# A change to a kernel

A Trainium2 kernel in raw Bass. Each change is traced through the code before it is run; then its result is given, and at the end why.

## The inputs

From the reference program:

~~~python
kernel_name = 'mk_perceiver_d1_seqx_r2_6ea839'
~~~

The reference program's inputs, by name, type and shape:

~~~text
x: float32 [1, 512, 512]
ctx_1024: float32 [1, 8192, 512]
L0_xattn_Wq: float32 [512, 512]
L0_xattn_Wk: float32 [512, 512]
L0_xattn_Wv: float32 [512, 512]
L0_xattn_gru_wi: float32 [1536, 512]
L0_xattn_gru_wh: float32 [1536, 512]
L0_xattn_gru_bi: float32 [1536]
L0_xattn_gru_bh: float32 [1536]
L0_xattn_slot_norm_w: float32 [512]
L0_xattn_input_norm_w: float32 [512]
L0_attn_w_qkv: float32 [1536, 512]
L0_attn_w_out: float32 [512, 512]
L0_attn_q_norm_w: float32 [32]
L0_attn_k_norm_w: float32 [32]
L0_ffn_proj_w: float32 [6, 512]
L0_ffn_anchors: float32 [6, 6]
L0_ffn_routing_temp: float32 []
L0_ffn_w1: float32 [6, 512, 256]
L0_ffn_w2: float32 [6, 256, 512]
~~~

## The kernel

This version passes the check below. Parts that the changes do not touch are left out, as marked.

~~~python
from contextlib import ExitStack
import numpy as np
import concourse.bass as bass
from concourse import mybir
F32 = mybir.dt.float32
F16 = mybir.dt.float16
BF16 = mybir.dt.bfloat16
ALU = mybir.AluOpType
ACT = mybir.ActivationFunctionType
AX = mybir.AxisListType
P = 128
D = 512
C = D // P
K = 512
TT = K // P
# ... lines 16 to 20 left out
H = 16
HD = D // H
HG = H // 4
# ... lines 24 to 29 left out
SCALE = float(D) ** -0.5
ATT_SCALE = float(HD) ** -0.5
S_X = 2.0 ** 10
# ... lines 33 to 48 left out
SIN = COS + TT * HD
IDENT = SIN + TT * HD
# ... lines 51 to 56 left out
S_V = 2.0 ** -14
S_R = 2.0 ** 12
PCOLS = 1280
P_AT = (0, 512, 1024, 896)
S_ROWS = (3, 2, 0, 1)
S_AT = {3: (0, 0), 2: (1, 0), 0: (1, 384), 1: (2, 0)}
P_BLOCKS = ((0,), (1, 3, 2))
P_SPAN = ((0, 512), (512, 1280))
def slot_kernel(nc, x, ctx, wq, wk, wv, wi_t, wh_u, win_b, small, half, wqkv_t, wout_t, w1_t, w2,
                proj_t, out):
    stack = ExitStack()
    with stack:
        def sb(name, shape, dt=F32):
            return stack.enter_context(nc.sbuf_tensor(name, shape, dt))
        def sem(name):
            return stack.enter_context(nc.semaphore(name))
        pt_dram = nc.dram_tensor("pt_scratch", (NT, P, 2 * C * P), F16, kind="Internal").ap()
        wu_dram = nc.dram_tensor("weight_units", (UNITS, P, 2 * C * P), F16, kind="Internal").ap()
        pn = sb("pn", [P, NT * 2 * D], F16)
        pt = sb("pt", [P, RING, 2, C, P], F16)
        cx = sb("cx", [P, RING, D])
        wr = sb("wr", [P, WRING, 2, C, P], F16)
        h32 = sb("h32", [P, C, K])
        hs = sb("hs", [P, 2, C, K], F16)
        qu = sb("qu", [P, 2, C, K], F16)
        ea = sb("ea", [P, 4, K])
        ah = sb("ah", [P, 2, 2, K], F16)
        acc = sb("acc", [P, K])
        diag = sb("diag", [P, TT, P])
        rb = sb("rb", [P, K])
# ... lines 87 to 89 left out
        ones = sb("ones", [P, P])
        st = sb("st", [P, 128])
        pj = sb("pj", [P, C * NE])
        ident = sm[:, IDENT:IDENT + P]
        ident16, zeros16 = hf[:, 0:P], hf[:, P:2 * P]
        identb, maskb = bm[:, 0:P], bm[:, P:2 * P]
        def pn_tile(t, part):
            return pn[:, bass.ds(t * (2 * D) + part * D, D)]
        def pn_w(t, part, c):
            return pn[:, bass.ds(t * (2 * D) + part * D + c * P, P)]
        pn32 = pn[:, :].bitcast(F32)
        def region(at, n):
            return pn32[:, at:at + n]
        base = NT * D
        GU = C * P
        W3 = 3 * NE
        pick = ea[:, 2:4].rearrange("p a k -> p (a k)").bitcast(F16)[0:W3, 0:NE * P].rearrange("p (e k) -> p e k", e=NE)
        def take(n):
            nonlocal base
            base -= n
            return region(base, n)
        w_all = take(GATE_UNITS * GU).rearrange("p (a g c e) -> p a g c e", a=C, g=6, c=C)
        w_units = w_all.rearrange("p a g c e -> p (a g c e)")
        wiT = take(C * 3 * D).rearrange("p (c e) -> p c e", c=C)
        wv_s = take(C * D).rearrange("p (c e) -> p c e", c=C)
        wq_s = take(C * D).rearrange("p (c e) -> p c e", c=C)
        wk_s = take(C * D).rearrange("p (c e) -> p c e", c=C)
        wqk = take(C * D).rearrange("p (c e) -> p c e", c=C)
        winb = take(D)
        x_s = take(TT * D).rearrange("p (t d) -> p t d", t=TT)
        assert base >= 4 * D
        TAIL_UNITS = 10 * C
# ... lines 122 to 131 stand in the diff
        assert TAIL_W + 6 * TT * D <= NT * D
        xh = [b.rearrange("p t d -> p (t d)").bitcast(F16).rearrange("p (a c t) -> p a c t", a=2, c=C) for b in (xnT, q_n)]
        qa = (cx[:, :, :].rearrange("p a d -> p (a d)").bitcast(F16).rearrange("p (h t) -> p h t", t=K),
              pt[:, :, :, :, :].rearrange("p s a c e -> p (s a c e)").rearrange("p (h t) -> p h t", t=K))
        ka = region(TAIL_W + 3 * TT * D, 2 * TT * D).bitcast(F16).rearrange("p (h t) -> p h t", t=K)
# ... lines 137 to 143 stand in the diff
        rope_t = wr[:, :, :, :, :].bitcast(F32).rearrange("p s a c k -> p (s a c k)")[:, 0:7 * D].rearrange("p (s d) -> p s d", s=7)
        banks = stack.enter_context(nc.psum_tensor("banks", [P, 8 * 512], F32))
        ps_all = banks[:, :]
        ps = [ps_all[:, i * 512:(i + 1) * 512] for i in range(8)]
        U = ps[0:4]
        SC = ps[4:6]
        RED, BC = ps[7], ps[7]
        QB = (ps[4], ps[5], ps[6], ps[0])
        slot_squares = (acc[:, :], rb[:, :], diag[:, :, :].rearrange("p a b -> p (a b)"), ea[:, 3])
        consts_in = sem("consts_in")
        x_in, wqk_in, wqk_rest_in, wh_in = (sem(n) for n in ("x_in", "wqk_in", "wqk_rest_in", "wh_in"))
        wi_in = [sem(f"wi_in{i}") for i in range(3)]
        ones_set = sem("ones_set")
        vec = sem("vec_step")
        pool_pow = sem("pool_pow")
        ln_stats = sem("ln_stats")
        x_normed = sem("x_normed")
        x_turned = sem("x_turned")
        slots_copied = sem("slots_copied")
        slots_high, slots_low = sem("slots_high"), sem("slots_low")
        wqk_mm, wqk_kept, wqk_sq = sem("wqk_mm"), sem("wqk_kept"), sem("wqk_sq")
        g_mm, g_kept = sem("g_mm"), sem("g_kept")
        gate_sq = sem("gate_sq")
        norm_sum = sem("norm_sum")
        norm_in = sem("norm_in")
        sq_summed = sem("sq_summed")
        scales_set = sem("scales_set")
        unit_high, unit_low = sem("unit_high"), sem("unit_low")
        unit_stored = [sem(f"unit_stored{i}") for i in range(WRING)]
        unit_in = [sem(f"unit_in{i}") for i in range(WRING)]
        unit_used = sem("unit_used")
# ... lines 175 to 197 left out
        PASSES = ((0, 3, 0), (3, 6, 1), (6, 9, 2), (9, 10, 3))
        def tail_src(k, g, j):
            if k == 2:
                return w2[bass.ds((g - 6) * (C * P) + j * P, P), :]
            w, first = ((wqkv_t, 0), (w1_t, 3), (None, 6), (wout_t, 9))[k]
            return w[j * P:(j + 1) * P, bass.ds((g - first) * D, D)] if k < 3 else w[j * P:(j + 1) * P, :]
        TAIL_SET = 5
        SWAP = (2, 6)
        HW32 = (rope_t[:, 4], rope_t[:, 5])
        qkv_mm = sem("qkv_mm")
        rope_sq, head_rms, qk_set = sem("rope_sq"), sem("head_rms"), sem("qk_set")
        head_r = sem("head_r")
        s_mm, s_max, m_set, m_turned, m_kept = (
            sem(n) for n in ("s_mm", "s_max", "m_set", "m_turned", "m_kept"))
        st_mm, e_set, pv_mm, att_set, att_high, att_low = (
            sem(n) for n in ("st_mm", "e_set", "pv_mm", "att_set", "att_high", "att_low"))
        qk_raw = sem("qk_raw_used")
        qk_kept_up = sem("qk_kept_up")
        aw_step, aw_pow = sem("aw_step"), sem("aw_pow")
        qk3_high, qk3_low, qk_turned, qk_kept = (sem(n) for n in ("qk3_high", "qk3_low", "qk_turned", "qk_kept"))
        v_set_act, v_set_dve, tail_set = (sem(n) for n in ("v_set_act", "v_set_dve", "tail_set"))
        o_mm = sem("o_mm")
        z_mm, router_exps, l_sub, w_set, w_turned, wT_kept = (
            sem(n) for n in ("z_mm", "router_exps", "l_sub", "w_set", "w_turned", "wT_kept"))
        h_mm, h_act, wb_mm, hw_set, y_mm = (sem(n) for n in ("h_mm", "h_act", "wb_mm", "hw_set", "y_mm"))
        LEAD_T = 3
        LEAD_S = RING
        pickers_set = sem("pickers_set")
        xh_high, xh_low = sem("xh_high"), sem("xh_low")
        x32_set, hw_high, hw_low = sem("x32_set"), sem("hw_high"), sem("hw_low")
# ... lines 228 to 233 stand in the diff
        qm = junk[:, :].rearrange("p (s i d) -> p s i d", s=4, i=TT)
        slot_stats = diag[:, 0, 0:2 * TT * 6].rearrange("p (i k s) -> p i k s", i=TT, k=2)
        rb16 = rb[0:W3, 0:K // 2].bitcast(F16)
        w3 = acc[:, 0:TT * W3 // 2].bitcast(F16).rearrange("p (t e) -> p t e", t=TT)
        tab = rb[:, :].rearrange("p (w t d) -> p w t d", w=4, t=TT)
        gb = sb("gb", [P, 3 * C])
        qk_rot = sem("qk_rot")
        def GB(a):
            return (ps[6], ps[4], ps[5], ps[7]) if a % 2 == 0 else ps[0:4]
        H_BANK = [(ps[4], ps[5], ps[1], ps[2])[q] if q < 4 else ps[4 + q % 2] for q in range(12)]
        O_BANK = (ps[4], ps[5], ps[6], ps[3])
        T_BANK = (ps[4:8], (ps[0], ps[1], ps[2], ps[7]))
        GELU = (ea[:, 0], ea[:, 1], qu_flat.bitcast(F32)[:, 0:K], qu_flat.bitcast(F32)[:, K:2 * K])
# ... lines 247 to 255 stand in the diff
            return (to[0:96, :, i * P:(i + 1) * P],
                    ps[4 + 2 * (n % 2) + half][0:96, :].bitcast(F16).rearrange("p (h t) -> p h t", t=P))
        def qa_rows(h, rows):
            return qa[h // 8][rows, h % 8]
        block = stack.enter_context(nc.Block())
        def iterations(eng, body):
            for it in range(ITERS):
                body(it, it == 0)
        def tiles(eng, body, first=0, last=NG):
            if first == last:
                return
            with eng.Fori(first, last) as g:
                for j in range(RING):
                    body(g, j)
        def ahead(g, j, k):
            return g + (j + k) // RING, (j + k) % RING
        def gate_unit(g, j):
            return w_units[:, bass.ds((g * GATE_LANES + j) * GU, GU)]
        def is_first(g):
            return isinstance(g, int) and g == 0
        @block.sync
        def _(sp):
            for half_in, h in ((wqk_in, slice(0, C // 2)), (wqk_rest_in, slice(C // 2, C))):
                for dst, src in ((wq_s, wq), (wk_s, wk)):
                    sp.dma_start(dst[:, h], src.rearrange("(c p) e -> p c e", p=P)[:, h]).then_inc(half_in, 16)
            sp.dma_start(sm[:, :], small).then_inc(consts_in, 16)
            sp.dma_start(hf[:, :], half).then_inc(consts_in, 16)
            sp.dma_start(winb, win_b).then_inc(consts_in, 16)
            sp.dma_start(pj[:, :], proj_t).then_inc(consts_in, 16)
            sp.dma_start(wv_s, wv.rearrange("(c p) e -> p c e", p=P)).then_inc(wi_in[0], 16)
            for gt in range(3):
                if gt == 2:
                    sp.dma_start(x_s, x[0].rearrange("(t p) d -> p t d", p=P)).then_inc(x_in, 16)
                e = slice(gt * D, (gt + 1) * D)
# ... lines 290 to 293 left out
            def load_ctx(g, j):
                sp.dma_start(cx[:, j, :], ctx_v[:, bass.ds((g * RING + j) * D, D)]).then_inc(cx_in[j], 16)
# ... lines 296 to 309 left out
            def turn_tile(g, j):
# ... lines 311 to 315 left out
                sp.dma_start_transpose(pt[:, j].rearrange("p a c e -> p (a c) e"), pn[:, bass.ds((g * RING + j) * (2 * D), 2 * D)])                    .then_inc(pt_in[j], 16)
# ... lines 317 to 350 left out
            for w in range(2):
                sp.dma_start(aw[:, w * HD:(w + 1) * HD],
                             small[0:HD, QW + w:QW + w + 1].rearrange("d w -> w d").to_broadcast([P, HD]),
# ... lines 354 to 384 left out
        def _(pool):
            pool.memset(ones[:, :], 1.0).then_inc(ones_set, 1)
# ... lines 387 to 444 left out
                pool.memset(ka[96:P, 4 * n:4 * n + 4], S_MAX).then_inc(tail_set, 1)
            pool.wait_ge(tail_set, 4)
            pool.memset(junk[:, :], 0.0).then_inc(tail_set, 1)
            pool.wait_ge(tail_set, TAIL_SET)
            def row_powers(n):
                for i in range(TT):
                    pool.wait_ge(ln_stats, n + i + 1)
                    power(st[:, 8 + i:9 + i], st[:, 12 + i:13 + i], 1, pool_pow)
            row_powers(1)
            def head_add(n):
                pool.wait_ge(qk_raw, n + 1)
                rot = rope_t[:, n % 2]
                pool.tensor_tensor(rot, rot, rope_t[:, SWAP[n % 2]], ALU.add).then_inc(qk_rot, 1)
            def head_scale(n):
                o = (n % 2) * 64
                pool.wait_ge(qk_rot, n + 1)
                pool.wait_ge(head_r, n + 1)
                rot = rope_t[:, n % 2].rearrange("p (h d) -> p h d", h=H)
                pool.tensor_tensor(rot, rot, rope_t[:, 5, o + 32:o + 32 + H].unsqueeze(2).to_broadcast([P, H, HD]), ALU.mult)\
                    .then_inc(qk_set, 1)
            def head_low(n):
                pool.wait_ge(qk_set, n + 1)
                pool.wait_ge(qk3_high, n + 1)
                at = 1 if n < TT else 2
                pool.tensor_tensor(qk3[n % 2][:, :, at], rope_t[:, n % 2].rearrange("p (h d) -> p h d", h=H),
                                   qk3[n % 2][:, :, 0], ALU.subtract).then_inc(qk3_low, 1)
            for n in range(2 * TT):
                if n == 0:
                    head_add(0)
                head_scale(n)
# ... lines 475 to 480 stand in the diff
                pool.wait_ge(s_max, 4 * h + 4)
                pool.tensor_scalar(scaled, nm, 1 / S_MAX, None, ALU.mult).then_inc(m_scaled, 1)
                pool.wait_ge(m_scaled, h + 1)
                pool.tensor_copy(qm[:, h % 4, :, 0], scaled).then_inc(m_high, 1)
                pool.wait_ge(m_high, h + 1)
                pool.tensor_tensor(qm[:, h % 4, :, 1], scaled, qm[:, h % 4, :, 0], ALU.subtract).then_inc(m_set, 1)
            def att_rest(g):
                pool.wait_ge(att_high, g + 1)
                pool.tensor_tensor(att_t[:, g, :, 1], att32[g % 2].rearrange("p (i t) -> p i t", i=TT), att_t[:, g, :, 0],
                                   ALU.subtract).then_inc(att_low, 1)
            for h in range(H):
                set_m(h)
                if h >= 8 and h % 4 == 0:
                    att_rest(h // 4 - 2)
            att_rest(HG - 2)
            row_powers(1 + TT)
        @block.scalar
        def _(act):
            def split_high(dst, src, scale, done):
                act.activation(dst, src, ACT.Copy, scale=scale).then_inc(done, 1)
            def square_slots(c):
                act.activation(slot_squares[c], h32[:, c], ACT.Square).then_inc(slot_sq, 1)
            act.wait_ge(consts_in, 64)
            act.wait_ge(wqk_kept, C)
            act.activation(ea[:, :, :], wqk, ACT.Square, accum_out=st[:, 20:21]).then_inc(wqk_sq, 1)
            def put_slots():
                for c in range(C):
                    act.wait_ge(x_turned, c + 1)
                    act.activation(h32[:, c], ps[c][:, :], ACT.Copy).then_inc(slots_copied, 1)
                    act.wait_ge(slots_copied, c + 1)
                    split_high(hs[:, 0, c], h32[:, c], S_X, slots_high)
                    if c < C - 1:
                        square_slots(c)
            for n in range(3 * C):
# ... lines 515 to 518 left out
                act.activation(w_all[:, :, G_PLACE[gt], c, :], ps[4 + n % 4][:, :].rearrange("p (a e) -> p a e", a=C),
                               ACT.Copy, scale=sm[:, WIN + c:WIN + c + 1]).then_inc(g_kept, 1)
# ... lines 521 to 537 left out
            def gate_high(g, j):
# ... lines 539 to 542 left out
                act.activation(wr[:, QK_UNITS + j, 0].rearrange("p c e -> p (c e)"), gate_unit(g, j), ACT.Copy,
                               scale=st[:, 26:27]).then_inc(unit_high, 1)
            def iteration(it, first):
# ... lines 546 to 557 left out
                def unit_half(g, j):
# ... lines 559 to 561 left out
                    act.activation(pn_tile(n, 0), cx[:, j, :], ACT.Copy, scale=aw[:, 92 + k:93 + k]).then_inc(part_high, 1)
                def square(g, j):
                    act.wait_ge(cx_in[j], 16 * g + 16)
                    act.activation(junk[:, :], cx[:, j, :], ACT.Square, scale=D ** -0.5 / S_X, accum_out=st[:, 40 + j:41 + j]).then_inc(cx_sq, 1)
                def soft(g, j):
                    act.wait_ge(nmaxed, it * NT + g * RING + j + 1)
                    act.activation(ea[:, j % 2], SC[j % 2][:, :], ACT.Exp, bias=st[:, 80 + j % 2:81 + j % 2],
                                   scale=st[:, 25:26], accum_out=st[:, 84 + j % 2:85 + j % 2]).then_inc(exped, 1)
                def high(g, j):
                    act.wait_ge(attn_set, it * NT + g * RING + j + 1)
                    act.activation(ah[:, j % 2, 0], ea[:, j % 2], ACT.Copy, scale=st[:, 92 + j % 2:93 + j % 2]).then_inc(attn_high, 1)
# ... lines 573 to 615 left out
                def high_slots(c):
                    split_high(hs[:, 0, c], h32[:, c], S_X, slots_high)
                for a in range(C):
# ... lines 619 to 626 left out
                    act.activation(ea[:, 0], A[0][:, :], ACT.Tanh, bias=gb[:, a:a + 1],
                                   scale=st[:, 27:28]).then_inc(tanh_r, 1)
# ... lines 629 to 638 left out
                    act.activation(ea[:, 1], A[1][:, :], ACT.Tanh, bias=gb[:, C + a:C + a + 1],
                                   scale=st[:, 27:28]).then_inc(tanh_z, 1)
# ... lines 641 to 644 left out
            def high_x(n, i):
                act.wait_ge(xn_turned, TT * n + i + 1)
                act.activation(xh[n][:, 0, :, i * P:(i + 1) * P], T_BANK[n][i].rearrange("p (c t) -> p c t", c=C), ACT.Copy,
                               scale=S_X).then_inc(xh_high, 1)
            for i in range(TT):
                high_x(0, i)
            def head_squares(n):
                act.wait_ge(qkv_mm, n + 1)
                act.activation(rope_t[:, 3 + n % 2], ps[n % 4][:, :], ACT.Square).then_inc(rope_sq, 1)
            def head_high(n):
                act.wait_ge(qk_set, n + 1)
                if n >= 2:
                    act.wait_ge(qk_turned, n - 1)
                src = rope_t[:, n % 2].rearrange("p (h d) -> p h d", h=H).unsqueeze(2).to_broadcast([P, H, 2, HD])
                to = qk3[n % 2][:, :, 0:3:2] if n < TT else qk3[n % 2][:, :, 0:2]
                act.activation(to, src, ACT.Copy).then_inc(qk3_high, 1)
            def keep_qk(n):
                act.wait_ge(qk_turned, n + 1)
                act.activation(*qk_halves(n, 1), ACT.Copy).then_inc(qk_kept_up, 1)
            act.wait_ge(aw_step, 3)
            head_squares(0)
            for n in range(2 * TT):
                act.wait_ge(head_sum, n + 1)
                if n >= 2:
                    act.wait_ge(head_r, n - 1)
                o = (n % 2) * 64
                act.activation(rope_t[:, 5, o + 16:o + 16 + H], rope_t[:, 5, o:o + H], ACT.Sqrt, scale=1 / HD,
                               bias=st[:, 78:79]).then_inc(head_rms, 1)
                if n + 1 < 2 * TT:
                    head_squares(n + 1)
                if n >= 3:
                    keep_qk(n - 3)
# ... lines 677 to 683 stand in the diff
                if n % 2 == 1:
                    copy_v(n - 2 * TT + 3)
            def exps(h, g):
                a, b = P_SPAN[g]
                act.wait_ge(st_mm, 2 * h + g + 1)
                if h >= 4:
                    act.wait_ge(pv_mm, h // 2 - 1)
                act.activation(e32[h % 4][:, a:b], ps_all[:, a:b], ACT.Exp, bias=aw[:, 68:69], scale=aw[:, 67:68]).then_inc(e_set, 1)
            def keep_m(h):
                act.wait_ge(m_turned, h + 1)
                act.activation(qa_rows(h, slice(96, P)), S_BANK[2][96:P, :].bitcast(F16)[:, K:2 * K], ACT.Copy).then_inc(m_kept, 1)
            def att_halves(g):
                act.wait_ge(att_set, 2 * (g + 1))
                act.activation(att_t[:, g, :, 0], att32[g % 2].rearrange("p (i t) -> p i t", i=TT), ACT.Copy).then_inc(att_high, 1)
            keep_m(0)
            for h in range(H):
                exps(h, 0)
                if h + 1 < H:
                    keep_m(h + 1)
                exps(h, 1)
                if h >= 7 and h % 4 == 3:
                    att_halves((h - 7) // 4)
            att_halves(HG - 1)
            def keep_xn(i):
                act.wait_ge(xh_low, TT + i + 1)
                act.activation(xnT[:, :, i * P:(i + 1) * P], T_BANK[1][i].rearrange("p (c t) -> p c t", c=C), ACT.Copy).then_inc(x32_set, 1)
            for i in range(TT):
                high_x(1, i)
                if i >= 1:
                    keep_xn(i - 1)
            keep_xn(TT - 1)
            act.wait_ge(z_mm, TT)
            act.activation(rope_t[:, 0, 0:TT * NE], ps[6][:, 0:TT * NE], ACT.Tanh, scale=1 / QUANT_TEMP).then_inc(router_exps, 1)
            def gelu(q):
# ... lines 718 to 720 left out
                act.activation(GELU[q % 4], H_BANK[q][:, :], ACT.Gelu_apprx_tanh, scale=st[:, 4:5]).then_inc(h_act, 1)
# ... lines 722 to 725 left out
            def weighed_high(q):
                act.wait_ge(hw_set, q + 1)
                act.activation(hwh[:, 0, q], HW32[(q + 1) % 2], ACT.Copy).then_inc(hw_high, 1)
# ... lines 729 to 735 left out
        def _(dve):
# ... lines 737 to 741 left out
            def split_low(dst, src, scale, high, done):
                dve.scalar_tensor_tensor(dst, src, scale, high, ALU.mult, ALU.subtract).then_inc(done, 1)
# ... lines 744 to 785 left out
            for c in range(C):
                dve.wait_ge(slots_high, c + 1)
                split_low(hs[:, 1, c], h32[:, c], S_X, hs[:, 0, c], slots_low)
# ... lines 789 to 791 left out
            step(dve.reciprocal(st[:, 22:23], st[:, 18:19]))
# ... lines 793 to 815 left out
            def gate_scales():
                dve.wait_ge(pool_pow, 3)
                step(dve.reciprocal(st[:, 23:24], st[:, 19:20]))
# ... lines 819 to 825 left out
            def tail_tables():
                dve.wait_ge(consts_in, 96)
                dve.tensor_tensor(aw[:, 0:HD], aw[:, 0:HD], aw[:, HD:2 * HD], ALU.mult).then_inc(aw_step, 1)
                dve.wait_ge(aw_step, 1)
                step(dve.tensor_tensor(aw[:, HD:2 * HD], aw[:, 0:HD], aw[:, 0:HD], ALU.mult))
                step(dve.reduce_sum(aw[:, 64:65], aw[:, HD:2 * HD], AX.X))
                dve.tensor_scalar(aw[:, 65:66], aw[:, 64:65], S_QK ** -2, TINY, ALU.mult, ALU.add).then_inc(aw_step, 1)
                cos_t = sm[:, COS:COS + TT * HD].rearrange("p (t d) -> p t d", t=TT)
                sin_t = sm[:, SIN:SIN + TT * HD].rearrange("p (t d) -> p t d", t=TT)
# ... lines 835 to 837 left out
                step(dve.tensor_scalar(aw[:, 0:HD], aw[:, 0:HD], aw[:, 66:67], None, ALU.mult))
                w_row = aw[:, 0:HD].unsqueeze(1).to_broadcast([P, TT, HD])
# ... lines 840 to 842 left out
                step(dve.reciprocal(aw[:, 69:70], aw[:, 66:67]))
                dve.tensor_scalar(aw[:, 67:68], aw[:, 69:70], ATT_SCALE / S_QK, None, ALU.mult).then_inc(vec, 1)
                count[0] += 1
                step(dve.reciprocal(aw[:, 72:76], aw[:, 92:96]))
                step(dve.tensor_scalar(st[:, 76:77], aw[:, 92:93], S_X, None, ALU.mult))
                step(dve.reciprocal(st[:, 77:78], st[:, 76:77]))
                step(dve.tensor_scalar(aw[:, 70:71], st[:, 77:78], aw[:, 75:76], 1 / S_V, ALU.mult, ALU.mult))
# ... lines 850 to 853 left out
            def iteration(it, first):
# ... lines 855 to 868 left out
                dve.tensor_scalar(st[:, 32:36], RED[:, 0:TT], 1 / D, EPS, ALU.mult, ALU.add).then_inc(sum_in, 1)
# ... lines 870 to 894 left out
                def weights(g, j):
                    T, b = it * NT + g * RING + j, j % 2
                    dve.wait_ge(exped, T + 1)
                    dve.reciprocal(st[:, 90 + b:91 + b], st[:, 84 + b:85 + b]).then_inc(soft_step, 1)
# ... lines 899 to 954 left out
                dve.reciprocal(st[:, 36:40], st[:, 32:36]).then_inc(gate_step, 1)
# ... lines 956 to 967 left out
                def low_slots(c):
                    dve.wait_ge(slots_high, C * (it + 1) + c + 1)
                    split_low(hs[:, 1, c], h32[:, c], S_X, hs[:, 0, c], slots_low)
                for a in range(C):
# ... lines 972 to 974 left out
                    if a == C - 1 and final:
                        dve.wait_ge(x1_in, 16)
                        for i in range(TT):
                            dve.wait_ge(back_turned, i + 1)
                            post(dve.tensor_tensor(x1[:, i, 0:D - P], x1[:, i, 0:D - P], ps[4 + i][:, 0:D - P], ALU.add))
                        dve.wait_ge(vec, count[0])
                        for i in range(TT):
                            post(dve.bn_stats(slot_stats[:, i, 0], x1[:, i, 0:D - P]))
# ... lines 983 to 1008 left out
            def slot_tile_stats(i):
                dve.wait_ge(back_turned, TT + i + 1)
                step(dve.tensor_tensor(x1[:, i, D - P:D], x1[:, i, D - P:D], ps[4 + i][:, D - P:D], ALU.add))
                step(dve.bn_stats(slot_stats[:, i, 1], x1[:, i, D - P:D]))
                step(dve.bn_aggr(st[:, 120 + 2 * i:122 + 2 * i], slot_stats[:, i]))
            def low_x(n, i):
                dve.wait_ge(xh_high, TT * n + i + 1)
                split_low(xh[n][:, 1, :, i * P:(i + 1) * P], T_BANK[n][i].rearrange("p (c t) -> p c t", c=C), S_X,
                          xh[n][:, 0, :, i * P:(i + 1) * P], xh_low)
            layer_norm_by_tile(x1, xn, 4, xn_set, slot_tile_stats, lambda i: low_x(0, i))
            def rotate(n):
                i, w = n % TT, n // TT
                src = ps[n % 4][:, :]
                cos = tab[:, 2 * w, i].unsqueeze(1).to_broadcast([P, H, HD])
                sn = tab[:, 2 * w + 1, i].rearrange("p (s d) -> p s d", s=2)
                sh = src.rearrange("p (h s d) -> p h s d", h=H, s=2)
                sw = rope_t[:, SWAP[n % 2]].rearrange("p (h s d) -> p h s d", h=H, s=2)
                rot = rope_t[:, n % 2]
                if n >= 2:
                    dve.wait_ge(qk3_low, n - 1)
                dve.tensor_tensor(rot.rearrange("p (h d) -> p h d", h=H), src.rearrange("p (h d) -> p h d", h=H),
                                  cos, ALU.mult)
                for s in range(2):
                    ins = dve.tensor_tensor(sw[:, :, s], sh[:, :, 1 - s], sn[:, s].unsqueeze(1).to_broadcast([P, H, HD // 2]),
                                            ALU.mult)
                ins.then_inc(qk_raw, 1)
            def head_norm(n):
                dve.wait_ge(rope_sq, n + 1)
                dve.reduce_sum(rope_t[:, 5, (n % 2) * 64:(n % 2) * 64 + H],
                               rope_t[:, 3 + n % 2].rearrange("p (h d) -> p h d", h=H), AX.X).then_inc(head_sum, 1)
            def keep_qk(n):
                dve.wait_ge(qk_turned, n + 1)
# ... lines 1041 to 1047 stand in the diff
                if n >= 3:
                    keep_qk(n - 3)
                o = (n % 2) * 64
                dve.wait_ge(head_rms, n + 1)
                dve.reciprocal(rope_t[:, 5, o + 32:o + 32 + H], rope_t[:, 5, o + 16:o + 16 + H]).then_inc(head_r, 1)
            dve.wait_ge(tail_set, TAIL_SET)
            for n in range(2 * TT - 3, 2 * TT):
                keep_qk(n)
                if n == 2 * TT - 2:
                    copy_v(1)
            def s_maximum(h, k):
                i = S_ROWS[k]
                b, at = S_AT[i]
                dve.wait_ge(s_mm, 4 * h + (1, 3, 3, 4)[k])
                if h >= 2:
                    dve.wait_ge(m_scaled, h - 1)
# ... lines 1064 to 1080 stand in the diff
                                  ALU.subtract).then_inc(last_att_low, 1)
            for h in range(2):
                for k in range(4):
                    s_maximum(h, k)
            dve.wait_ge(v_set_act, 2)
            copy_v(TT - 1)
            for h in range(H):
                if h + 2 < H:
                    for k in range(4):
                        s_maximum(h + 2, k)
                if h >= 4 and h % 2 == 0:
                    invert(h // 2 - 2)
                    divide(h // 2 - 2)
            for pair in range(H // 2 - 2, H // 2):
                invert(pair)
                divide(pair)
            att_rest(HG - 1)
            def attention_tile_stats(i):
                dve.wait_ge(o_mm, i + 1)
                step(dve.scalar_tensor_tensor(x1[:, i], O_BANK[i][:, :], aw[:, 70:71], x1[:, i], ALU.mult, ALU.add))
                step(dve.bn_stats(st[:, 96 + 6 * i:102 + 6 * i], x1[:, i]))
                step(dve.bn_aggr(st[:, 120 + 2 * i:122 + 2 * i], st[:, 96 + 6 * i:102 + 6 * i]))
            layer_norm_by_tile(x1, xn, 8, xn_set, attention_tile_stats, lambda i: low_x(1, i))
            step(dve.reduce_sum(st[0:W3, 32:32 + NE], ident[0:W3, 0:W3].rearrange("p (k e) -> p e k", e=NE), AX.X))
            dve.tensor_copy(pick, st[0:W3, 32:32 + NE].unsqueeze(2).to_broadcast([W3, NE, P])).then_inc(pickers_set, 1)
            q_r = rope_t[:, 0, 0:TT * NE].rearrange("p (t d) -> p t d", t=TT)
            prod = rope_t[:, 1, 0:TT * NE * NE].rearrange("p (t e d) -> p t e d", t=TT, e=NE)
            logit = rope_t[:, 2, 0:TT * NE]
            lg = logit.rearrange("p (t e) -> p t e", t=TT)
            top = rope_t[:, 2, 192:192 + TT]
            gt_, eq_ = (rope_t[:, 3, o:o + TT * NE * NE].rearrange("p (t e d) -> p t e d", t=TT, e=NE) for o in (0, 160))
# ... lines 1112 to 1115 left out
            step(dve.reciprocal(st[:, 54:55], st[:, 53:54]))
# ... lines 1117 to 1137 left out
            step(dve.reciprocal(top, top))
# ... lines 1139 to 1146 left out
            dve.tensor_copy(rb16, ps[6][0:W3, :].bitcast(F16)[:, 0:K]).then_inc(wT_kept, 1)
# ... lines 1148 to 1164 left out
        def _(pe):
            def mm(o, w, r, start=True, stop=True, **kw):
                return pe.matmul(o, w, r, start=start, stop=stop, **kw)
            def turn(o, i):
                return pe.transpose(o, i, ident)
            def busy(n, bank):
                for _ in range(n):
                    mm(bank[:, :], zeros16, tail_w[:, W2, 0])
            pe.wait_ge(ones_set, 1)
            for _ in range(10):
                mm(ps[7][:, 0:P], ones[:, :], ones[:, :])
            for first_k, half_in in ((0, wqk_in), (C // 2, wqk_rest_in)):
                pe.wait_ge(half_in, 32)
                for c in range(C):
                    for k in range(first_k, first_k + C // 2):
                        ins = mm(ps[c][:, :], wq_s[:, k, c * P:(c + 1) * P], wk_s[:, k, :], k == 0, k == C - 1)
                    if first_k:
                        ins.then_inc(wqk_mm, 1)
            def gate_product(n):
# ... lines 1184 to 1186 left out
                for k in range(C):
                    ins = mm(ps[4 + n % 4][:, :], wv_s[:, k, c * P:(c + 1) * P], wiT[:, k, gt * D:(gt + 1) * D], k == 0, k == C - 1)
# ... lines 1189 to 1204 left out
            mm(ps[0][:, 0:1], ones[:, :], st[:, 20:21]).then_inc(norm_sum, 1)
            for n in range(6, 12):
                gate_product(n)
            def iteration(it, first):
                def unit_part(u, bank, move, starts, stops, chunks=range(C), ready=None):
                    if 0 in chunks:
                        pe.wait_ge(unit_in[u % WRING], it * (16 * (UNITS // WRING)) + 16 * (u // WRING + 1))
                    for c in chunks:
                        if ready is not None:
                            ready(c)
                        for pi, (a, b) in enumerate(PARTS3):
                            ins = mm(bank[:, :], wr[:, u % WRING, a, c, :], move[:, b, c, :],
# ... lines 1217 to 1219 left out
                def slot_sums():
                    for i in range(TT):
                        ins = mm(RED[:, i:i + 1], acc[:, i * P:(i + 1) * P], ones[:, 0:1])
                    ins.then_inc(sum_mm, 1)
                def broadcast(n):
                    pe.wait_ge(diag_set, TT * (2 * it + n + 1))
                    mm(BC[:, :], ones[:, :], diag[:, :, :].rearrange("p a b -> p (a b)")).then_inc(bc_mm, 1)
# ... lines 1227 to 1229 left out
                if first:
                    for f in range(C):
# ... lines 1232 to 1235 left out
                        unit_part(f, QB[f], hs, True, True, range(C), slots_ready if f == 0 else None)
                        if f == 0:
# ... lines 1238 to 1241 left out
                            mm(ps[3][:, 0:1], ones[:, :], st[:, 21:22]).then_inc(norm_sum, 1)
                        elif f == 1:
                            broadcast(0)
                else:
                    pe.wait_ge(h_new, C * it - 1)
                    for f in range(C):
# ... lines 1248 to 1251 left out
                        unit_part(f, QB[f], hs, True, False, range(C - 1), slots_ready if f == 0 else None)
                    slots_ready(C - 1)
                    for f in range(C):
                        if f == 2:
                            broadcast(0)
                        unit_part(f, QB[f], hs, False, True, range(C - 1, C))
# ... lines 1258 to 1260 left out
                def scores(g, j, ready=None):
                    pe.wait_ge(pt_in[j], it * (16 * NG) + (16 * g + 16))
                    for c in range(C):
                        if ready is not None:
                            ready(c)
                        for pi, (a, b) in enumerate(PARTS3):
                            ins = mm(SC[j % 2][:, :], pt[:, j, a, c, :], qu[:, b, c, :], c == 0 and pi == 0, c == C - 1 and pi == 2)
                    ins.then_inc(scored, 1)
                def update(g, j, last=False):
# ... lines 1270 to 1272 left out
                    for c in range(C):
                        for pi, (a, b) in enumerate(PARTS3):
                            ins = mm(U[c][:, :], pn_w(t, a, c), ah[:, j % 2, b], False, last and pi == 2, skip_group_check=True)
# ... lines 1276 to 1285 left out
                for c in range(C):
                    mm(U[c][:, :], zeros16, qu[:, 0, 0, :], True, False, skip_group_check=True)
# ... lines 1288 to 1294 left out
                if it == 1:
                    pe.wait_ge(cx_ms, NT + TAIL_UNITS)
                    mm(ps[6][:, 0:4], ones[:, :], aw[:, 80:84]).then_inc(norm_sum, 1)
                for j in range(RING):
                    if j == RING - 1:
                        if it == 1:
                            pe.wait_ge(norm_in, 3)
                        unit_part(QK_UNITS, GB(0)[0], hs, True, False)
# ... lines 1303 to 1310 left out
                for a in range(C):
# ... lines 1312 to 1316 left out
                    if a > 0:
                        unit_part(u0, B[0], hs, True, False)
                    else:
                        pe.wait_ge(exped, (it + 1) * NT)
                    unit_part(u0 + 1, B[1], hs, True, False, range(C // 2))
                    if a == 0:
                        broadcast(1)
                    unit_part(u0 + 1, B[1], hs, True, False, range(C // 2, C))
# ... lines 1325 to 1330 left out
                    unit_part(u0 + 2, B[2], hs, True, True)
# ... lines 1332 to 1338 left out
            for i in range(TT):
                turn(ps[4 + i][:, (C - 1) * P:D], h32[:, C - 1, i * P:(i + 1) * P]).then_inc(back_turned, 1)
# ... lines 1341 to 1345 left out
            def qkv(n, chunks=range(C)):
# ... lines 1347 to 1352 left out
                for c in chunks:
                    for pi, (a, b) in enumerate(PARTS3):
                        ins = mm(ps[n % 4][:, :], xh[0][:, b, c, i * P:(i + 1) * P], tail_w[:, C * w + c, a],
                                 c == 0 and pi == 0, c == C - 1 and pi == 2)
                if C - 1 in chunks:
                    ins.then_inc(qkv_mm, 1)
            def turn_qk(n):
# ... lines 1360 to 1364 left out
                for h in range(H):
# ... lines 1366 to 1382 left out
            pe.wait_ge(mask_set, 2)
            pe.wait_ge(pickers_set, 1)
            pe.wait_ge(tail_set, TAIL_SET)
            def s_product(h, k):
                i = S_ROWS[k]
                b, at = S_AT[i]
                w = (i + 1) * P
                if h >= 1:
                    pe.wait_ge(s_max, 4 * (h - 1) + (1, 3, 3, 4)[k])
                    if b == 2:
                        pe.wait_ge(m_kept, h)
                mm(S_BANK[b][:, at:at + w], qa_rows(h, slice(0, 96))[:, i * P:(i + 1) * P], ka[0:96, h, 0:w], True, False,
                   skip_group_check=True)
                mm(S_BANK[b][:, at + i * P:at + w], identb, maskb, False, True, skip_group_check=True).then_inc(s_mm, 1)
            def turn_m(h):
                pe.wait_ge(m_set, h + 1)
                for i in range(TT):
                    ins = pe.transpose(S_BANK[2][96:P, :].bitcast(F16)[:, K + i * P:K + (i + 1) * P], qm[:, h % 4, i], ident16,
                                       tile_position=(0, 96))
                ins.then_inc(m_turned, 1)
            def st_product(h):
                pe.wait_ge(m_kept, h + 1)
                for g, blocks in enumerate(P_BLOCKS):
                    if h >= 1:
                        pe.wait_ge(e_set, 2 * (h - 1) + g + 1)
                    for b in blocks:
                        o = ps_all[:, P_AT[b]:P_AT[b] + K - b * P]
                        mm(o, ka[:, h, b * P:(b + 1) * P], qa_rows(h, slice(0, P))[:, b * P:K], True, False, skip_group_check=True)
                        ins = mm(o[:, 0:P], maskb, identb, False, True, skip_group_check=True)
                    ins.then_inc(st_mm, 1)
            def pv(pair, half):
# ... lines 1414 to 1431 stand in the diff
                s_product(0, k)
            qkv(3 * TT - 1, range(C // 2, C))
            turn_m(0)
            for k in range(4):
                s_product(1, k)
            def attention_out(g):
                pe.wait_ge(att_high, g + 1)
                if g < HG - 1:
                    pe.wait_ge(att_low, g + 1)
                else:
                    pe.wait_ge(last_att_low, 1)
                for i in range(TT):
                    for pi, (a, b) in enumerate(PARTS3):
                        ins = mm(O_BANK[i][:, :], att_t[:, g, i, a], tail_w[:, WOUT + g, b], g == 0 and pi == 0,
                                 g == HG - 1 and pi == 2, skip_group_check=True)
                    if g == HG - 1:
                        ins.then_inc(o_mm, 1)
            pe.wait_ge(v_set_act, 2)
            for h in range(H):
                st_product(h)
                if h + 1 < H:
                    turn_m(h + 1)
                if h + 2 < H:
                    for k in range(3):
                        s_product(h + 2, k)
                if h >= 2:
                    pv(h // 2 - 1, h % 2)
                if h + 2 < H:
                    s_product(h + 2, 3)
            pv(H // 2 - 1, 0)
            pv(H // 2 - 1, 1)
            pe.wait_ge(att_set, H // 2 - 1)
            for g in range(HG):
                attention_out(g)
            def router(i):
                pe.wait_ge(x32_set, i + 1)
                for c in range(C):
                    ins = mm(ps[6][:, i * NE:(i + 1) * NE], xnT[:, c, i * P:(i + 1) * P], pj[:, c * NE:(c + 1) * NE], c == 0, c == C - 1)
# ... lines 1470 to 1475 left out
            def hidden(q):
                if q >= 4:
                    pe.wait_ge(h_act, (q - 3) if q < 6 else q - 1)
                for c in range(C):
                    for pi, (a, b) in enumerate(PARTS3):
                        ins = mm(H_BANK[q][:, :], tail_w[:, W1 + 4 * (q // 4) + c, a, (q % 4) * P:(q % 4 + 1) * P], xh[1][:, b, c, :],
                                 c == 0 and pi == 0, c == C - 1 and pi == 2)
                ins.then_inc(h_mm, 1)
            def weight_rows(e):
                if e >= 2:
                    pe.wait_ge(hw_set, 2 * (e - 1))
                mm(ps[6 + e % 2][:, :], pick[:, e], rb16).then_inc(wb_mm, 1)
            def expert_out(q):
                pe.wait_ge(hw_low, q + 1)
                for i in range(TT):
                    for pi, (a, b) in enumerate(PARTS3):
                        ins = mm(ps[i][:, :], hwh[:, b, q, i * P:(i + 1) * P], tail_w[:, W2 + q, a], q == 0 and pi == 0,
# ... lines 1493 to 1520 left out
def layouts(x, ctx_1024, L0_xattn_Wq, L0_xattn_Wk, L0_xattn_Wv, L0_xattn_gru_wi, L0_xattn_gru_wh,
# ... lines 1522 to 1526 left out
    rows = lambda a: np.broadcast_to(f(a).reshape(1, -1), (P, f(a).size))
    half = HD // 2
    inv = (1.0 / np.float32(10000.0) ** (np.arange(half, dtype=np.float32) * np.float32(2.0) / np.float32(HD))).astype(np.float32)
    ang = np.arange(K, dtype=np.float32)[:, None] * inv[None, :]
    cos, sin = np.cos(ang), np.sin(ang)
    by_tile = lambda a: a.reshape(TT, P, HD).transpose(1, 0, 2).reshape(P, TT * HD)
    cos = by_tile(np.concatenate([cos, cos], axis=1).astype(np.float32))
    sin = by_tile(np.concatenate([-sin, sin], axis=1).astype(np.float32))
    lower = rows(np.tril(np.ones((NE, NE), np.float32), -1))
    small = np.concatenate([
        cols(L0_xattn_gru_bi, 12), cols(L0_xattn_gru_bh, 12), cols(L0_xattn_slot_norm_w, C), cols(L0_xattn_input_norm_w, C),
        np.tile(f(L0_attn_q_norm_w), 4)[:, None], np.tile(f(L0_attn_k_norm_w), 4)[:, None], rows(L0_ffn_routing_temp),
        rows(L0_ffn_anchors), lower, cos, sin, np.eye(P, dtype=np.float32)], axis=1)
    wh_u = f(L0_xattn_gru_wh).reshape(3, C, P, C, P).transpose(4, 1, 0, 3, 2)
    return {
        "x": f(x), "ctx": f(ctx_1024), "wq": f(L0_xattn_Wq), "wk": f(L0_xattn_Wk), "wv": f(L0_xattn_Wv),
        "wi_t": f(L0_xattn_gru_wi).T, "wh_u": wh_u, "win_b": rows(L0_xattn_input_norm_w), "small": small,
        "half": np.concatenate([np.eye(P), np.zeros((P, P))], axis=1).astype(np.float16),
        "wqkv_t": f(L0_attn_w_qkv).T, "wout_t": f(L0_attn_w_out).T,
        "w1_t": f(L0_ffn_w1).transpose(1, 0, 2).reshape(D, NE * DE), "w2": f(L0_ffn_w2).reshape(NE * DE, D),
        "proj_t": f(L0_ffn_proj_w).reshape(NE, C, P).transpose(2, 1, 0).reshape(P, C * NE),
    }
def kernel(**inputs):
# ... lines 1550 to 1558 left out
    args.append(nc.dram_tensor("out_0", (1, K, D), F32, kind="ExternalOutput").ap())
# ... lines 1560 to 1562 left out
~~~

## The check

Each version is built for the chip and then run in the instruction-level simulator with its race detector on. The run must end, and the outputs must be finite and agree with the reference within bounds. A version can fail by a data race, a semaphore race, a deadlock, NaN or inf, wrong values, a read of memory that it has not written, or a refusal by the build. The simulator fills memory that was never written with NaN and refuses most reads of bytes that still belong to an earlier tile.

## Change 1, to the kernel above

~~~diff
--- before.py
+++ after.py
@@ -122,10 +122,10 @@
         W1, W2, WOUT = 3 * C, 6 * C, 9 * C
         tail_w = region(0, TAIL_UNITS * GU).bitcast(F16).rearrange("p (u a e) -> p u a e", u=TAIL_UNITS, a=2)
         hwh = region(0, 12 * K).bitcast(F16).rearrange("p (a q t) -> p a q t", a=2, q=12)
-        ATT_AT = TT * D + 2 * HD
+        ATT_AT = 2 * TT * D
         att_t = region(ATT_AT, 4 * GU).bitcast(F16).rearrange("p (g i a t) -> p g i a t", g=HG, i=TT, a=2)
-        att32 = [region(ATT_AT + (4 + n) * GU, GU) for n in range(2)]
-        sum_r = region(ATT_AT + 6 * GU, GU)
+        att32 = [hs[:, :, :, :].rearrange("p a c k -> p (a c k)").bitcast(F32)[:, n * K:(n + 1) * K] for n in range(2)]
+        sum_r = hs[:, :, :, :].rearrange("p a c k -> p (a c k)").bitcast(F32)[:, 2 * K:3 * K]
         TAIL_W = TAIL_UNITS * GU
         vals = [region(TAIL_W + i * TT * D, TT * D).rearrange("p (t d) -> p t d", t=TT) for i in range(6)]
         x1, xn, xnT, q_n, k_n, v_n = vals
@@ -137,7 +137,7 @@
         hs_flat, qu_flat = (b[:, :, :, :].rearrange("p a c k -> p (a c k)") for b in (hs, qu))
         h32_flat = h32[:, :, :].rearrange("p c k -> p (c k)")
         ea_flat = ea[:, :, :].rearrange("p a k -> p (a k)")
-        v32 = region(0, TT * D).rearrange("p (t d) -> p t d", t=TT)
+        v_ones = region(0, 2 * TT * D).rearrange("p (t h s d) -> p t h s d", t=TT, h=H, s=2)
         e32 = (region(TAIL_W + 2 * TT * D, PCOLS), qu_flat.bitcast(F32)[:, 0:PCOLS], h32_flat[:, 0:PCOLS],
                region(TAIL_W + 5 * TT * D, PCOLS))
         qk3 = [ea_flat[:, n * 768:(n + 1) * 768].bitcast(F16).rearrange("p (h a d) -> p h a d", h=H, a=3) for n in range(2)]
@@ -228,6 +228,7 @@
         head_sum = sem("head_sum")
         mask_set = sem("mask_set")
         att_rsum = sem("att_rsum")
+        v_ones_set = sem("v_ones_set")
         m_scaled, m_high, last_att_low = sem("m_scaled"), sem("m_high"), sem("last_att_low")
         junk = sb("junk", [P, D], F16)
         aw = sb("aw", [P, 128])
@@ -247,9 +248,6 @@
         S_BANK = ps[4:7]
         ST_BANK = ps[0:3]
         PV_BANK = (ps[3], ps[7])
-        def pv_rows(pair):
-            at = 64 * (pair % 2)
-            return slice(at, at + 64), slice(64 - at, P - at)
         def qk_halves(n, half):
             i = n % TT
             to = qa[half] if n < TT else ka[:, 8 * half:8 * half + 8]
@@ -475,6 +473,8 @@
                 if n + 1 < 2 * TT:
                     head_add(n + 1)
                 head_low(n)
+            pool.wait_ge(qkv_mm, 2 * TT)
+            pool.memset(v_ones[:, :, :, 1], 1.0).then_inc(v_ones_set, 1)
             def set_m(h):
                 nm = aw[:, 96 + 4 * (h % 2):100 + 4 * (h % 2)]
                 scaled = aw[:, 104 + 4 * (h % 2):108 + 4 * (h % 2)]
@@ -677,7 +677,7 @@
                 head_high(n)
             def copy_v(i):
                 act.wait_ge(qkv_mm, 2 * TT + i + 1)
-                act.activation(v32[:, i], ps[i][:, :], ACT.Copy, scale=S_V).then_inc(v_set_act, 1)
+                act.activation(v_ones[:, i, :, 0], ps[i][:, :].rearrange("p (h d) -> p h d", h=H), ACT.Copy, scale=S_V).then_inc(v_set_act, 1)
             act.wait_ge(tail_set, TAIL_SET)
             for n in range(2 * TT - 3, 2 * TT):
                 keep_qk(n)
@@ -1041,7 +1041,7 @@
                 dve.tensor_copy(*qk_halves(n, 0)).then_inc(qk_kept, 1)
             def copy_v(i):
                 dve.wait_ge(qkv_mm, 2 * TT + i + 1)
-                dve.tensor_scalar(v32[:, i], ps[i][:, :], S_V, None, ALU.mult).then_inc(v_set_dve, 1)
+                dve.tensor_scalar(v_ones[:, i, :, 0], ps[i][:, :].rearrange("p (h d) -> p h d", h=H), S_V, None, ALU.mult).then_inc(v_set_dve, 1)
             for n in range(2 * TT):
                 head_norm(n)
                 rotate(n)
@@ -1064,17 +1064,20 @@
                 dve.tensor_reduce(aw[:, 96 + 4 * (h % 2) + i:97 + 4 * (h % 2) + i], S_BANK[b][:, at:at + (i + 1) * P], AX.X,
                                   ALU.max, negate=True).then_inc(s_max, 1)
             def invert(pair):
-                rows, sums = pv_rows(pair)
                 dve.wait_ge(pv_mm, pair + 1)
-                dve.reciprocal(sum_r[rows], PV_BANK[pair % 2][sums, :]).then_inc(att_rsum, 1)
+                for k in range(2):
+                    ins = dve.reciprocal(sum_r[64 * k:64 * k + HD], PV_BANK[pair % 2][64 * k + HD:64 * k + 2 * HD, :])
+                ins.then_inc(att_rsum, 1)
             def divide(pair):
-                rows, sums = pv_rows(pair)
                 dve.wait_ge(att_rsum, pair + 1)
                 if pair >= 4:
                     dve.wait_ge(att_high, pair // 2 - 1)
                     dve.wait_ge(att_low, pair // 2 - 1)
-                dve.tensor_tensor(att32[pair // 2 % 2][rows], PV_BANK[pair % 2][rows, :], sum_r[rows], ALU.mult)\
-                    .then_inc(att_set, 1)
+                for k in range(2):
+                    at = (2 * (pair % 2) + k) * HD
+                    ins = dve.tensor_tensor(att32[pair // 2 % 2][at:at + HD], PV_BANK[pair % 2][64 * k:64 * k + HD, :],
+                                            sum_r[64 * k:64 * k + HD], ALU.mult)
+                ins.then_inc(att_set, 1)
             def att_rest(g):
                 dve.wait_ge(att_high, g + 1)
                 dve.tensor_tensor(att_t[:, g, :, 1], att32[g % 2].rearrange("p (i t) -> p i t", i=TT), att_t[:, g, :, 0],
@@ -1414,18 +1417,17 @@
                 if pair == 0 and half == 0:
                     pe.wait_ge(v_set_act, 2)
                     pe.wait_ge(v_set_dve, 2)
+                    pe.wait_ge(v_ones_set, 1)
                 if half == 0:
                     pe.wait_ge(e_set, 4 * pair + 4)
                     if pair >= 2:
                         pe.wait_ge(att_set, pair - 1)
                 for b in ((0, 3), (1, 2))[half]:
-                    for part in range(2):
-                        for k in range(2):
-                            h = 2 * pair + k
-                            at = (64 * (pair % 2 ^ part)) + k * HD
-                            v = v32[:, b, h * HD:(h + 1) * HD] if part == 0 else ones[:, 0:HD]
-                            ins = mm(PV_BANK[pair % 2][at:at + HD, b * P:K], v, e32[h % 4][:, P_AT[b]:P_AT[b] + K - b * P],
-                                     b == 0, b == TT - 2, skip_group_check=True, tile_position=(0, at))
+                    for k in range(2):
+                        h = 2 * pair + k
+                        ins = mm(PV_BANK[pair % 2][64 * k:64 * k + 64, b * P:K], v_ones[:, b, h].rearrange("p s d -> p (s d)"),
+                                 e32[h % 4][:, P_AT[b]:P_AT[b] + K - b * P],
+                                 b == 0, b == TT - 2, skip_group_check=True, tile_position=(0, 64 * k))
                 if half == 1:
                     ins.then_inc(pv_mm, 1)
             for k in range(4):
~~~

### Trace

1. Hunks in order.
 - Layout: `ATT_AT` goes from 2112 to 4096 floats. `att32` and `sum_r` move from the pn region into `hs`.
 - `v32` (2048 floats at 0) becomes `v_ones` (4096 floats at 0, axes t h s d).
 - New semaphore `v_ones_set`; `pv_rows` is removed.
 - Pool: waits for `qkv_mm` at 8, then memsets `v_ones[:, :, :, 1]`.
 - Both `copy_v` functions write `v_ones[:, i, :, 0]`.
 - `invert` and `divide` become two 32-row instructions each.
 - `pv`: one 64-column matmul per head replaces separate value and ones matmuls, and there is an added wait for `v_ones_set`.

2. Space and overlap. GU = 512 floats. `v_ones` has 4·16·2·32 = 4096 floats, so it covers tail units 0 to 7. `att_t` takes 4·GU = 2048 floats, so it covers 4096 to 6143, which is units 8 to 11. W1 starts at unit 12, float 6144. `qkv` reads `tail_w[:, C * w + c, a]`, so q uses units 0 to 3, k uses 4 to 7 and v uses 8 to 11. The two new areas touch each other without overlapping, and neither reaches W1, W2 or WOUT.

3. Does the wider `v_ones` overwrite k weights still being read? Value tile 0 is copied at `qkv_mm` ≥ 9, after products 0 to 7 and the first v product. The Pool memset waits for `qkv_mm` ≥ 8, which is the last k product. The Trainium skill's TensorE page says matmuls start and complete in program order, so the count covers all eight products. The v products still running read units 8 to 11, outside `v_ones`. The old buffer ended at unit 3; the added units 4 to 7 are dead by the count of 8.

4. Can `att_t` be written while v products read units 8 to 11? Its first write is `att_halves(0)` after `att_set` ≥ 2. `att_set` follows `pv_mm`, and `pv` waits for `v_set_act` 2 and `v_set_dve` 2, the last of which is tile 3 at `qkv_mm` 12. All v products are finished by then.

5. Who fills `v_ones`? ACT copies tiles 0 and 2 (n = 5 gives 0, n = 7 gives 2), DVE copies tiles 1 and 3, and Pool sets the s = 1 slots of all four. PE waits for 2, 2 and 1 before pair 0. The writers interleave at 32-float runs but name disjoint bytes. The operand shapes are [128, 16, 32] on both sides of each copy. Pool writes SBUF only, so its memset is legal.

6. Could the Pool wait block? Pool reaches it after its head loop, whose n = 7 step already depends on product 7. PE needs nothing from `set_m` to finish product 7. The later `turn_m(0)` gets its `m_set` after the memset, without a cycle.

7. Is `hs` free? It holds 2·4·512 halves, 2048 floats per partition. `att32` takes 0 to 1023 and `sum_r` takes 1024 to 1535. The printed readers of `hs` are the PE gate and query products; `xh` lies in xnT and q_n. The first `invert` follows `pv_mm` ≥ 1, long after those matmuls on PE's ordered queue, and PE itself waited for the split writes it consumed. `hs_flat` is defined, but no printed line uses it; any use in the left-out lines cannot be judged. The bitcast of a flattened tile has the same form as `qu_flat.bitcast(F32)`.

8. `pv` by hand, pair 0. Half 0, b = 0: k = 0 writes rows 0 to 63 of ps[3], columns 0 to 511, with start, at tile position (0, 0). k = 1 writes rows 64 to 127 with start at (0, 64). The stationary `v_ones[:, 0, h]` is 64 contiguous floats, 32 values then 32 ones. Start clears bits only over the quadrants written, so k = 1 leaves quadrants 0 and 1 alone. Then b = 3 adds columns 384 to 511, b = 1 adds 128 to 511, and b = 2 adds 256 to 511 with stop. The result is values in rows 64k to 64k+31 and sums in rows 64k+32 to 64k+63. Pair 7 uses ps[7] in the same way.

9. `invert`: k = 0 reads rows 32 to 63 into `sum_r[0:32]`, and k = 1 reads rows 96 to 127 into `sum_r[64:96]`. These are the sum rows, and b = 0 wrote all 512 columns. Every start is a quadrant start. `divide`: PV rows 64k and `sum_r` rows 64k share a start, with one PSUM input and one SBUF input, so the limit of one PSUM tensor and the two-SBUF-input hazard are both respected. Output rows are 0 and 32 for even pairs, 64 and 96 for odd ones. Head 4g+3 lands at 96, matching the old `k * HD` plus 64 placement and hence the rows of Wout.

10. Does the single increment on the second instruction cover the first? The skill describes the VectorE queue as strict FIFO, and both instructions run on VectorE, so the second completing implies the first. The consumer of `sum_r` waits for `att_rsum` ≥ pair + 1, so the read after write is fenced.

11. The old `sum_r` rows alternated with pair parity; now rows 0 to 31 and 64 to 95 are reused every pair. Can `invert(1)` overwrite while `divide(0)` still reads? `pv_mm` ≥ 2 does not imply `att_set` ≥ 1. Both are VectorE instructions in order, however. The VectorE page's measured hazard is read after write; here an older read precedes a younger write, and the skill states that the next op does not start until the pipe empties. The write after write on `sum_r` is separated by the `att_rsum` wait inside `divide(0)`.

12. PV bank reuse: pair 2 waits for `att_set` ≥ 1, so both divides of pair 0 are finished, since the increment sits on the second. `att32` reuse at pair 4 keeps the waits for `att_high` ≥ 1 and `att_low` ≥ 1. `hwh` later covers floats 0 to 6143, as before, and its writes follow `h_act`, which comes after the output products on PE.

13. Weighing: index maps, PSUM bits, start partitions and the new semaphore all agree. The riskiest new access is the `sum_r` rewrite by `invert(pair)` after `divide(pair - 1)`, closed by VectorE's in-order execution. The next is the memset over k weights, closed by `pool.wait_ge(qkv_mm, 2 * TT)`. A left-out user of `hs` stays a small remaining doubt. The forecast is a pass.

Verdict before the run: it passes the check (chance of passing: 86 in 100).

### Result

The version failed with a data race.

~~~text
RaceCondition: Single-core race (core 0)
WRITE(hs) without proper synchronization with prior op READ(hs) which is DVE instruction #1745, but this WRITE is only synchronized with DVE instructions through #1744.
Prior Instruction I-5075 : DVE TensorTensor wait:S[att_low]>=1 out=[dt.float32@hs_set:[[2048, 32], [1, 512]]] in=[dt.float32@banks_set+1536:[[4096, 32], [1, 512]], dt.float32@hs_set+1024:[[2048, 32], [1, 512]]] op=AluOpType.mult 
Current Instruction I-5090 : DVE Reciprocal wait:S[pv_mm]>=6 out=[dt.float32@hs_set+1024:[[2048, 32], [1, 512]]] in=[dt.float32@banks_set+134656:[[4096, 32], [1, 512]]] 
  Fil
~~~

## Trying a fix

The current instruction is the k = 0 reciprocal of `invert(5)`: `pv_mm` >= 6, ps[7] (134656 = 32·4096 + 3584), output at hs+1024, `sum_r[0:32]`. The prior one, DVE #1745, is the k = 0 multiply of `divide(4)`, which reads those bytes. Its `att_rsum` wait covers only through the reciprocals, #1744. PE finishes `pv(5, 1)` in pass h = 13, having waited only for `att_set` >= 4, the divides through pair 3, and for maxima issued before `divide(4)`. The change's fixed `sum_r[64 * k:64 * k + HD]` replaced rows alternating by pair, so step 11's reliance on queue order fails. `invert(pair)` must wait for `divide(pair - 1)`: `att_set` >= pair. One wait there also covers pairs 6 and 7, and leaves the layout alone.

~~~diff
--- before.py
+++ after.py
@@ -1066,4 +1066,6 @@
             def invert(pair):
                 dve.wait_ge(pv_mm, pair + 1)
+                if pair >= 1:
+                    dve.wait_ge(att_set, pair)
                 for k in range(2):
                     ins = dve.reciprocal(sum_r[64 * k:64 * k + HD], PV_BANK[pair % 2][64 * k + HD:64 * k + 2 * HD, :])
~~~

`att_set` rises once per pair, on the second multiply, so a count of pair covers both reads of `divide(pair - 1)` before `sum_r` is rewritten. That increment comes earlier on the same engine and needs nothing later, so no cycle arises; later increments are ordered after the wait. No space is added. The remaining risk is a second fault hidden behind this one, most likely a left-out use of `hs`. A pass is expected. Chance of passing: 90 in 100.

The patched version passed the check.

The run confirms that the race is gone and that no further fault stood behind it; the patched version was not run on a chip. The patch cures the fault and keeps the whole change. Pairs 5 to 7 needed the wait; for pairs 1 to 4 it repeats order the maxima supply. By the printed code, alternating `sum_r` between the idle 32-row blocks by pair parity would also serve; that was not run.

## Why change 1 failed

The message shows that queue order on VectorE does not count: there a same-engine write over a read needs a wait or an explicit drain. Before the change each row half came back two pairs later, behind `att_set`. On a chip, harm is unlikely (not run). VectorE is strict FIFO, and in the reported pair the second multiply of `divide(4)` and four maxima lie between. The Trainium skill's VectorE page measures read-after-write only, and there one intervening op removed it.

The trace in hindsight. Step 11 asked the right question, noted that "`pv_mm` ≥ 2 does not imply `att_set` ≥ 1", and then closed it with "Both are VectorE instructions in order". It assumed that the checker accepts queue order for a read followed by a write. The kernel's own `dve.wait_ge(att_rsum, pair + 1)` and its alternating rows were grounds for doubt.

Step 11 also cited the pipe drain without the VectorE page's qualification that a next op that is not held starts earlier. It tried only pair 1, where the score chain happens to supply the order; the trips from h = 12 on would have shown the gap. Step 13 named this very access as the riskiest and repeated the same closing. Step 7's list of the printed readers of `hs` leaves out VectorE's `split_low`, which reads `hs[:, 0, c]`; the fault does not come from there. Step 10's order claim concerns completion of two adjacent instructions and holds: the patched version relies on it when one `att_set` increment covers both multiplies.

To carry over. When a change makes a scratch buffer be reused every trip instead of every second trip, find a semaphore path or an explicit drain between the last read and the next write, even on one VectorE queue. Run the final trips too, where conditional work that supplied the path indirectly has stopped.
